# A change to a kernel

A Trainium2 kernel in Tile for eight cores. Each change is traced through the code before it is run; then its result is given, and at the end why.

## The inputs

From the reference program:

~~~python
kernel_name = 'mk_sandwich_d1_jaxref_r8_5c4851'
_drawn_inputs = setup_float32
def setup_float32(seed: int=0):
    np.random.seed(seed)
    _w = jnp.asarray
    def _L0_attn_setup():
        import jax, jax.numpy as jnp
        import numpy as np
        B, L, IN_DIM = (4, 256, 128)
        H, D = (16, 64)
        OUT_DIM = 128
        key = jax.random.key(0)
        k1, k2, k3 = jax.random.split(key, 3)
        inputs = jax.random.normal(k1, (B, L, IN_DIM), dtype=jnp.float32)
        W_qkv = jax.random.normal(k2, (IN_DIM, 3 * H * D), dtype=jnp.float32) * IN_DIM ** (-0.5)
        W_out = jax.random.normal(k3, (H * D, OUT_DIM), dtype=jnp.float32) * (H * D) ** (-0.5)
        return {'inputs': inputs, 'W_qkv': W_qkv, 'W_out': W_out}
    _L0_attn_in = _L0_attn_setup()
    def _L0_ffn_setup():
        import jax, jax.numpy as jnp
        import numpy as np
        D_MODEL = 128
        D_FF = 512
        N_EXPERTS = 8
        INIT_SCALE = 0.1
        def _trunc_normal(key, shape, std):
            return std * jax.random.truncated_normal(key, -2.0, 2.0, shape, dtype=jnp.float32)
        key = jax.random.key(0)
        ks = jax.random.split(key, 5)
        x = jax.random.normal(ks[0], (4, 128, D_MODEL), dtype=jnp.float32)
        router_W = _trunc_normal(ks[1], (D_MODEL, N_EXPERTS), INIT_SCALE / np.sqrt(D_MODEL))
        router_b = jnp.zeros((N_EXPERTS,), dtype=jnp.float32)
        W1 = _trunc_normal(ks[2], (N_EXPERTS, D_MODEL, D_FF), INIT_SCALE / np.sqrt(D_MODEL))
        b1 = jnp.zeros((N_EXPERTS, D_FF), dtype=jnp.float32)
        W2 = _trunc_normal(ks[3], (N_EXPERTS, D_FF, D_MODEL), INIT_SCALE / np.sqrt(D_FF))
        b2 = jnp.zeros((N_EXPERTS, D_MODEL), dtype=jnp.float32)
        return {'x': x, 'router_W': router_W, 'router_b': router_b, 'W1': W1, 'b1': b1, 'W2': W2, 'b2': b2}
    _L0_ffn_in = _L0_ffn_setup()
    _d = {'L0_attn_inputs': _L0_attn_in['inputs'], 'L0_attn_W_qkv': _L0_attn_in['W_qkv'], 'L0_attn_W_out': _L0_attn_in['W_out'], 'L0_ffn_router_W': _L0_ffn_in['router_W'], 'L0_ffn_router_b': _L0_ffn_in['router_b'], 'L0_ffn_W1': _L0_ffn_in['W1'], 'L0_ffn_b1': _L0_ffn_in['b1'], 'L0_ffn_W2': _L0_ffn_in['W2'], 'L0_ffn_b2': _L0_ffn_in['b2']}
    _x0 = _d['L0_attn_inputs']
    _d['L0_attn_inputs'] = jax.random.normal(jax.random.fold_in(jax.random.key(0), 1), (2, 1024, 128), dtype=_x0.dtype)
    del _x0
    return _d
def setup_float32(seed=0):
    import zlib
    import numpy as np
    out = dict(_drawn_inputs(seed))
    spreads = {'L0_ffn_router_b': (0.0, 0.1), 'L0_ffn_b1': (0.0, 0.1), 'L0_ffn_b2': (0.0, 0.1)}
    factors = {}
    for name, (base, spread) in spreads.items():
        noise = np.random.default_rng([zlib.crc32(name.encode()), seed]).standard_normal(out[name].shape)
        drawn = base * np.exp(spread * noise) if base else spread * noise
        out[name] = jnp.asarray(drawn.astype(out[name].dtype))
    for name, factor in factors.items():
        out[name] = (out[name] * factor).astype(out[name].dtype)
    return out
def setup_inputs():
    return {k: jnp.asarray(v).astype(jnp.bfloat16) for k, v in setup_float32(0).items()}
~~~

## The kernel

This version passes the check below.

~~~python
from contextlib import ExitStack
from concourse import mybir
import concourse.bass as bass
from concourse.masks import make_identity
F32 = mybir.dt.float32
F16 = mybir.dt.float16
BF = mybir.dt.bfloat16
U32 = mybir.dt.uint32
AF = mybir.ActivationFunctionType
ALU = mybir.AluOpType
GROUPS = [list(range(8))]
BANK = 2048
def input_shard_spec():
    return {"L0_attn_inputs": (None, ("core_a", "core_b", "hbm"), None)}
def kernel(tc, ins, outs):
    nc = tc.nc
    x = ins["L0_attn_inputs"]
    wqkv = ins["L0_attn_W_qkv"]
    wout = ins["L0_attn_W_out"]
    rw = ins["L0_ffn_router_W"]
    rb = ins["L0_ffn_router_b"]
    w1 = ins["L0_ffn_W1"]
    b1 = ins["L0_ffn_b1"]
    w2 = ins["L0_ffn_W2"]
    b2 = ins["L0_ffn_b2"]
    out = outs[0]
    with ExitStack() as es:
        cst = es.enter_context(tc.sbuf_pool(name="cst", bufs=1))
        wk = es.enter_context(tc.sbuf_pool(name="wk", bufs=2))
        pP = es.enter_context(tc.sbuf_pool(name="pP", bufs=7))
        ps = es.enter_context(tc.psum_pool(name="ps", bufs=1))
        turn = {"S": 0, "M": 0, "z": 0}
        places = {"S": (0, 2), "M": (6, 7), "z": (0, 1, 2), "O": (4,)}
        def psum(kind, shape, dtype, name):
            n = turn.get(kind, 0)
            turn[kind] = n + 1
            spots = places[kind]
            return ps.tile(shape, dtype, name=f"{name}_{n}", offset=BANK * spots[n % len(spots)])
        xs = cst.tile([128, 2, 128], BF, name="xs")
        nc.sync.dma_start(out=xs[:], in_=x[:, :, :].rearrange("b p d -> p b d"))
        nc.scalar.preload_act_table_set("natural_log_exp_and_others")
        wq = cst.tile([128, 3, 128], BF, name="wq")
        pid = nc.sync.partition_id()
        nc.sync.dma_start(
            out=wq[:],
            in_=wqkv[:, :].rearrange("d (t c) -> d t c", t=3)[:, :, bass.ds(pid * 128, 128)],
        )
        eps = cst.tile([128, 1], F32, name="eps")
        nc.vector.memset(eps[:], 1e-5)
        ident = cst.tile([128, 128], F16, name="ident")
        make_identity(nc, ident[:])
        identf = cst.tile([128, 128], F32, name="identf")
        make_identity(nc, identf[:])
        V = cst.tile([128, 16, 2, 65], F16, name="V")
        nc.gpsimd.memset(V[:, :, :, 64:65], 1.0)
        iota8 = cst.tile([128, 8], F32, name="iota8")
        nc.gpsimd.iota(iota8[:], pattern=[[1, 8]], base=0, channel_multiplier=0, allow_small_or_imprecise_dtypes=True)
        def rstd_of(var, tag):
            r = wk.tile([128, 1], F32, name="r" + tag)
            lnv = wk.tile([128, 1], F32, name="lnv" + tag)
            nc.scalar.activation(lnv[:], var, AF.Ln, bias=eps[:])
            nc.scalar.activation(r[:], lnv[:], AF.Exp, scale=-0.5)
            return r
        def stats(src, tag, pool=None):
            st = wk.tile([128, 6], F32, name="st" + tag)
            mv = (pool or wk).tile([128, 2], F32, name="mv" + tag)
            nc.vector.bn_stats(st[:], src)
            nc.vector.bn_aggr(mv[:], st[:])
            return mv
        XT = [cst.tile([128, 8, 128], F16, name=f"XT{b}") for b in range(2)]
        OT = [cst.tile([128, 8, 128], F16, name=f"OT{b}") for b in range(2)]
        ORx = [cst.tile([128, 8, 128], F16, name=f"OR{b}") for b in range(2)]
        OUTB = [cst.tile([128, 128], BF, name=f"OUTB{b}") for b in range(2)]
        OUTG = [cst.tile([128, 8, 128], BF, name=f"OUTG{b}") for b in range(2)]
        cc = es.enter_context(tc.collective(
            replica_groups=GROUPS,
            shared_outs=[t[:] for t in XT + ORx + OUTG], sems=6))
        def send(k, dst, src, **pat):
            inc = cc.remote_dma_broadcast_einops(dst[:], src[:], remote_sem=cc.sems[k], **pat)
            cc.wait_inc(cc.sems[k], inc, acquire=[dst[:]])
        mvx = []
        for b in range(2):
            mv = stats(xs[:, b, :], f"x{b}", cst)
            mvx.append(mv)
            r = rstd_of(mv[:, 1:2], "x")
            xn = wk.tile([128, 128], F16, name="xn")
            nc.vector.tensor_scalar(xn[:], xs[:, b, :], mv[:, 0:1], r[:], ALU.subtract, ALU.mult)
            pt = psum("M", [128, 128], F16, "pt")
            nc.tensor.transpose(pt[:], xn[:], ident[:])
            xnT = cst.tile([128, 128], F16, name=f"xnT{b}")
            nc.vector.tensor_copy(xnT[:], pt[:])
            send(b, XT[b], xnT, repeat="R p c -> S p R c")
        xf32 = []
        xc32 = []
        for b in range(2):
            t = cst.tile([128, 128], F32, name=f"xf32_{b}")
            nc.gpsimd.tensor_copy(t[:], xs[:, b, :])
            xf32.append(t)
            t = cst.tile([128, 128], F32, name=f"xc32_{b}")
            nc.gpsimd.tensor_scalar(t[:], xs[:, b, :], mvx[b][:, 0:1], None, ALU.subtract)
            xc32.append(t)
        wo = cst.tile([128, 8, 128], BF, name="wo")
        w1s = cst.tile([128, 8, 128, 4], BF, name="w1s")
        w2s = cst.tile([128, 8, 4, 128], BF, name="w2s")
        b1r = cst.tile([128, 128, 4], BF, name="b1r")
        b2r = cst.tile([128, 128], BF, name="b2r")
        sel = cst.tile([128, 8, 128], BF, name="sel")
        nc.gpsimd.memset(b1r[:], 0.0)
        nc.gpsimd.memset(b2r[:], 0.0)
        nc.gpsimd.memset(sel[:], 1.0)
        nc.gpsimd.affine_select(out=sel[:], in_=sel[:], pattern=[[-1, 8], [0, 128]], compare_op=ALU.is_equal, fill=0.0, base=0, channel_multiplier=1)
        b1c = cst.tile([128, 4, 8], F32, name="b1c")
        identb = cst.tile([8, 8], BF, name="identb")
        rwb = cst.tile([128, 8], BF, name="rwb")
        rwf = cst.tile([128, 8], F32, name="rwf")
        rbb = cst.tile([128, 8], BF, name="rbb")
        def load_weights():
            gate = cst.tile([1, 1], F16, name="gate")
            g = nc.sync.dma_start(out=gate[:], in_=XT[1][0:1, 0, 0:1])
            loads = [
                (wo[:], wout[:, :].rearrange("(r p) n -> p r n", p=128)),
                (rwb[:], rw[:, :]),
                (rbb[:], rb[:].unsqueeze(0).to_broadcast([128, 8])),
                (b1r[0:8, :, :], b1[:, :].rearrange("e (p c) -> e p c", c=4)),
                (b2r[0:8, :], b2[:, :]),
            ]
            for e in range(0, 8, 4):
                loads.append((w1s[:, e:e + 4, :, :], w1[e:e + 4, :, :].rearrange("e d (p c) -> d e p c", c=4)))
            for e in range(0, 8, 4):
                loads.append((w2s[:, e:e + 4, :, :], w2[e:e + 4, :, :].rearrange("e (p c) n -> p e c n", c=4)))
            with tc.issue_after(g.ins):
                for dst, src in loads:
                    nc.sync.dma_start(out=dst, in_=src)
            nc.vector.tensor_copy(rwf[:], rwb[:])
            nc.vector.tensor_copy(identb[:], ident[0:8, 0:8])
        def prep_b1():
            pb = psum("M", [128, 4, 8], BF, "pb")
            for c in range(4):
                nc.tensor.transpose(pb[:, c, :], b1r[0:8, :, c], identb[:])
            nc.vector.tensor_copy(b1c[:], pb[:])
        KT = [[cst.tile([128, 512], F16, name=f"KT{b}{c}") for c in range(2)] for b in range(2)]
        QT = [[cst.tile([128, 512], F16, name=f"QT{b}{c}") for c in range(2)] for b in range(2)]
        RC = cst.tile([128, 4, 2, 4], F32, name="RC")
        def proj(b, c, t):
            xc = XT[b][:, 4 * c:4 * c + 4, :].rearrange("p r c -> p (r c)")
            pm = psum("M", [128, 512], F32, "pm")
            nc.tensor.matmul(pm[:], lhsT=wq[:, t, :], rhs=xc, start=True, stop=True)
            nc.vector.tensor_copy((QT, KT)[t][b][c][:], pm[:])
        def proj_first():
            xc = XT[0][:, 0:4, :].rearrange("p r c -> p (r c)")
            parts = []
            for bank, t, lo, hi, eng in ((0, 0, 0, 256, 0), (1, 0, 256, 512, 1), (2, 1, 0, 128, 0), (3, 1, 128, 512, 1)):
                pm = ps.tile([128, 512], F32, name=f"pf{bank}", offset=BANK * bank)
                nc.tensor.matmul(pm[:, 0:hi - lo], lhsT=wq[:, t, :], rhs=xc[:, lo:hi], start=True, stop=True)
                dst = (QT, KT)[t][0][0][:, lo:hi]
                if eng:
                    nc.scalar.copy(dst, pm[:, 0:hi - lo])
                else:
                    nc.vector.tensor_copy(dst, pm[:, 0:hi - lo])
        def projv(b, c):
            pm = psum("M", [128, 4, 128], F32, "pm")
            for t in range(4):
                nc.tensor.matmul(pm[:, t, :], lhsT=XT[b][:, 4 * c + t, :], rhs=wq[:, 2, :], start=True, stop=True)
            blk = 8 * b + 4 * c
            nc.vector.tensor_copy(V[:, blk:blk + 4, :, 0:64], pm[:].rearrange("p t (h e) -> p t h e", h=2))
        steps = []
        for b in range(2):
            for c in range(2):
                js = list(range(4 * c + 4))
                packs = [[(j, 128 * max(0, j - 4 * c))] for j in js[:-2]] + [[(js[-2], 0), (js[-1], 256)]]
                if (b, c) == (1, 1):
                    packs = [packs[i] for i in (0, 4, 5, 6, 1, 2, 3)]
                for i, pk in enumerate(packs):
                    steps.append((b, c, pk, i == 0, i == len(packs) - 1))
        Pt = {}
        otile = {}
        def scores(k):
            b, c, pk, first, last = steps[k]
            s = psum("S", [128, 2, 512], F32, "s")
            for j, col in pk:
                n = 512 - 128 * max(0, j - 4 * c)
                for h in range(2):
                    nc.tensor.matmul(
                        s[:, h, col:col + n],
                        lhsT=KT[b][j // 4][64 * h:64 * h + 64, 128 * (j % 4):128 * (j % 4) + 128],
                        rhs=QT[b][c][64 * h:64 * h + 64, 512 - n:512],
                        start=True, stop=True)
            lo = pk[0][1]
            hi = pk[-1][1] + 512 - 128 * max(0, pk[-1][0] - 4 * c)
            P = pP.tile([128, 2, 512], F16, name="P", tag="P")
            nc.scalar.activation(P[:, :, lo:hi], s[:, :, lo:hi], AF.Exp, scale=0.125)
            for j, col in pk:
                if j >= 4 * c:
                    dg = P[:, :, col:col + 128]
                    nc.gpsimd.affine_select(out=dg, in_=dg, pattern=[[0, 2], [1, 128]], compare_op=ALU.is_ge, fill=0.0, base=0, channel_multiplier=-1)
            Pt[k] = P
        def values(k):
            b, c, pk, first, last = steps[k]
            if first:
                otile[b, c] = psum("O", [128, 2, 512], F32, "o")
            o = otile[b, c]
            P = Pt.pop(k)
            for j, col in pk:
                q0 = max(0, j - 4 * c)
                order = list(range(q0 + 1, 4)) + [q0] if j >= 4 * c else list(range(4))
                for h in range(2):
                    for i, qb in enumerate(order):
                        nc.tensor.matmul(
                            o[:, h, 65 * qb:65 * qb + 65],
                            lhsT=P[:, h, col + 128 * (qb - q0):col + 128 * (qb - q0) + 128],
                            rhs=V[:, 8 * b + j, h, :],
                            start=(j == 0 and i == 0), stop=(last and j == pk[-1][0]), skip_group_check=True)
        onorm = {}
        def normalise(b, c):
            o = otile[b, c]
            oo = o[:, :, 0:260].rearrange("p h (q e) -> p h q e", e=65)
            rc = RC[:, 2 * b + c, :, :]
            nc.vector.reciprocal(rc, oo[:, :, :, 64])
            on = wk.tile([128, 4, 2, 64], F16, name="on")
            for q in range(0, 4, 2):
                nc.vector.tensor_tensor(
                    on[:, q:q + 2, :, :].rearrange("p q h e -> p h q e"), oo[:, :, q:q + 2, 0:64],
                    rc[:, :, q:q + 2].unsqueeze(3).to_broadcast([128, 2, 2, 64]), ALU.mult)
            onorm[b, c] = on
        def flip(b, c):
            on = onorm.pop((b, c))
            pt = psum("M", [128, 4, 128], F16, "ptO")
            for q in range(4):
                nc.tensor.transpose(pt[:, q, :], on[:, q, :, :].rearrange("p h e -> p (h e)"), ident[:])
            nc.vector.tensor_copy(OT[b][:, 4 * c:4 * c + 4, :], pt[:])
        def exchange(b):
            send(2 + b, ORx[b], OT[b], rearrange="R p S c -> S p R c")
        F = {}
        def small(name):
            return wk.tile([128, 1], F32, name=name)
        def front1(b):
            a = psum("M", [128, 128], F32, "a")
            for r in range(8):
                nc.tensor.matmul(a[:], lhsT=ORx[b][:, r, :], rhs=wo[:, r, :], start=(r == 0), stop=(r == 7))
            mva = stats(a[:], "a")
            junk = wk.tile([128, 128], F32, name="junk")
            cov = small("cov")
            nc.vector.scalar_tensor_tensor(junk[:], a[:], 1.0 / 64, xc32[b][:], ALU.mult, ALU.mult, accum_out=cov[:])
            F[b] = dict(a=a, mva=mva, cov=cov, acc=None, h={}, y={})
        def front2(b):
            F[b]["ra"] = rstd_of(F[b]["mva"][:, 1:2], "a")
        def front3(b):
            f = F[b]
            tv = small("tv")
            nc.vector.tensor_scalar(tv[:], f["mva"][:, 1:2], f["ra"][:], f["cov"][:], ALU.mult, ALU.add)
            vu = small("vu")
            nc.vector.tensor_scalar(vu[:], tv[:], f["ra"][:], mvx[b][:, 1:2], ALU.mult, ALU.add)
            f["vu"] = vu
        def front4(b):
            F[b]["ru"] = rstd_of(F[b]["vu"][:], "u")
        def front5(b):
            f = F[b]
            u = wk.tile([128, 128], F32, name="u")
            nc.vector.scalar_tensor_tensor(u[:], f["a"][:], f["ra"][:], xf32[b][:], ALU.mult, ALU.add)
            mr = small("mr")
            nc.vector.tensor_tensor(mr[:], f["mva"][:, 0:1], f["ra"][:], ALU.mult)
            mu = small("mu")
            nc.vector.tensor_tensor(mu[:], mr[:], mvx[b][:, 0:1], ALU.add)
            x2 = wk.tile([128, 128], F32, name="x2")
            nc.gpsimd.tensor_scalar(x2[:], u[:], mr[:], None, ALU.subtract)
            f.update(u=u, mu=mu, x2=x2)
        def front6(b):
            f = F[b]
            xf = wk.tile([128, 128], F32, name="xf")
            nc.vector.tensor_scalar(xf[:], f["u"][:], f["mu"][:], f["ru"][:], ALU.subtract, ALU.mult)
            f["xf"] = xf
        def front7(b):
            f = F[b]
            pt = psum("M", [128, 128], F32, "ptx")
            nc.tensor.transpose(pt[:], f["xf"][:], identf[:])
            xT16 = wk.tile([128, 128], BF, name="xT16")
            nc.vector.tensor_copy(xT16[:], pt[:])
            xT32 = wk.tile([128, 128], F32, name="xT32")
            nc.vector.tensor_copy(xT32[:], pt[:])
            f.update(xT16=xT16, xT32=xT32)
        def router1(b):
            f = F[b]
            pl = psum("M", [128, 8], F32, "pl")
            nc.tensor.matmul(pl[:], lhsT=f["xT32"][:], rhs=rwf[:], start=True, stop=True)
            lg = wk.tile([128, 8], F32, name="lg")
            nc.vector.tensor_tensor(lg[:], pl[:], rbb[:], ALU.add)
            mx = wk.tile([128, 8], F32, name="mx")
            nc.vector.max(out=mx[:], in_=lg[:])
            nmx = small("nmx")
            nc.vector.tensor_scalar(nmx[:], mx[:, 0:1], -1.0, None, ALU.mult)
            ix = wk.tile([128, 8], U32, name="ix")
            nc.vector.max_index(ix[:], mx[:], lg[:])
            f.update(lg=lg, nmx=nmx, ix=ix)
        def router2(b):
            f = F[b]
            ex = wk.tile([128, 8], F32, name="ex")
            sm = small("sm")
            nc.scalar.activation(ex[:], f["lg"][:], AF.Exp, bias=f["nmx"][:], accum_out=sm[:])
            f["sm"] = sm
        def router3(b):
            f = F[b]
            ixf = small("ixf")
            nc.vector.tensor_copy(ixf[:], f["ix"][:, 0:1])
            g = small("g")
            nc.vector.reciprocal(g[:], f["sm"][:])
            gt = wk.tile([128, 8], F32, name="gt")
            nc.vector.tensor_scalar(gt[:], iota8[:], ixf[:], g[:], ALU.is_equal, ALU.mult)
            f["gt"] = gt
        ON_DVE = (1, 3)
        BY_CHUNK = (2, 5)
        def up_bias(b, e):
            f = F[b]
            z = psum("z", [128, 4, 128], F32, "z")
            if e not in BY_CHUNK:
                for c in range(4):
                    nc.tensor.matmul(z[:, c, :], lhsT=b1r[:, :, c], rhs=sel[:, e, :], start=(c == 0), stop=False, skip_group_check=True)
            f["h"][e] = z
        def up(b, e):
            f = F[b]
            if e not in f["h"]:
                up_bias(b, e)
            z = f["h"][e]
            for c in range(4):
                nc.tensor.matmul(z[:, c, :], lhsT=w1s[:, e, :, c], rhs=f["xT16"][:], start=(e in BY_CHUNK and c == 0), stop=(c == 3), skip_group_check=True)
        def relu(b, e):
            z = F[b]["h"][e]
            hT = wk.tile([128, 4, 128], BF, name="hT", tag="hT", bufs=6)
            if e in ON_DVE:
                nc.vector.tensor_scalar(hT[:], z[:], 0.0, None, ALU.max)
            elif e in BY_CHUNK:
                for c in range(4):
                    nc.scalar.activation(hT[:, c, :], z[:, c, :], AF.Relu, bias=b1c[:, c, e:e + 1])
            else:
                nc.scalar.activation(hT[:], z[:], AF.Relu)
            F[b]["h"][e] = hT
        def down(b, e):
            f = F[b]
            k = e // 3
            if e % 3 == 0:
                n = min(3, 8 - e)
                f["y"][k] = ps.tile([128, 3, 128], F32, name=f"y{b}{k}", offset=BANK * (3 + k))
                for i in range(n):
                    nc.tensor.matmul(f["y"][k][:, i, :], lhsT=sel[:, e + i, :], rhs=b2r[:], start=(i == 0), stop=False, skip_group_check=True)
            yv = f["y"][k][:, e % 3, :]
            hT = f["h"].pop(e)
            for c in range(4):
                nc.tensor.matmul(yv, lhsT=hT[:, c, :], rhs=w2s[:, e, c, :], start=False, stop=(c == 3), skip_group_check=True)
        def gather_y(b, e):
            f = F[b]
            gt = f["gt"]
            yv = f["y"][e // 3][:, e % 3, :]
            nacc = wk.tile([128, 128], F32, name="acc", tag="acc", bufs=2)
            if f["acc"] is None:
                nc.vector.tensor_scalar(nacc[:], yv, gt[:, e:e + 1], None, ALU.mult)
            else:
                nc.vector.scalar_tensor_tensor(nacc[:], yv, gt[:, e:e + 1], f["acc"][:], ALU.mult, ALU.add)
            f["acc"] = nacc
        def back1(b):
            F[b]["mvf"] = stats(F[b]["acc"][:], "f")
        def back2(b):
            F[b]["rf"] = rstd_of(F[b]["mvf"][:, 1:2], "f")
        def back3(b):
            f = F[b]
            t = wk.tile([128, 128], F32, name="t")
            nc.vector.tensor_scalar(t[:], f["acc"][:], f["mvf"][:, 0:1], f["rf"][:], ALU.subtract, ALU.mult)
            nc.vector.tensor_tensor(OUTB[b][:], t[:], f["x2"][:], ALU.add)
            send(4 + b, OUTG[b], OUTB[b], repeat="R p c -> S p R c")
            nc.sync.dma_start(out=out[b, :, :].rearrange("(r p) d -> p r d", p=128), in_=OUTG[b][:])
        load_weights()
        ET = mybir.EngineType
        es.enter_context(tc.manual_schedule(engines={ET.PE, ET.Activation, ET.DVE}))
        proj_first()
        extra = {
            0: [lambda: projv(0, 0), lambda: proj(0, 1, 0)],
            2: [lambda: proj(0, 1, 1)],
            4: [lambda: projv(0, 1)],
            5: [lambda: proj(1, 0, 1)],
            6: [lambda: proj(1, 0, 0)],
            8: [lambda: projv(1, 0)],
            9: [lambda: proj(1, 1, 1)],
            11: [lambda: proj(1, 1, 0)],
            12: [lambda: projv(1, 1)],
            14: [prep_b1],
            16: [lambda: front1(0)],
            17: [lambda: front2(0), lambda: front3(0)],
            18: [lambda: front4(0), lambda: front5(0), lambda: front6(0)],
        }
        nsteps = len(steps)
        pend = []
        waiting = []
        def retire(k):
            b, c, _, first, last = steps[k]
            values(k)
            if last:
                normalise(b, c)
                pend.append((k + (4 if c else 6), b, c))
        def flip_due(k):
            if pend and pend[0][0] <= k:
                _, b, c = pend.pop(0)
                flip(b, c)
                if c == 1:
                    exchange(b)
        for k in range(nsteps):
            scores(k)
            for fn in extra.get(k, ()):
                fn()
            waiting.append(k)
            n = 0
            while waiting and waiting[0] <= k - (4 if steps[waiting[0]][3] and waiting[0] else 2) and n < 2:
                retire(waiting.pop(0))
                n += 1
            flip_due(k)
        flip_due(18)
        retire(18)
        front7(0)
        retire(19)
        up(0, 0)
        relu(0, 0)
        up(0, 1)
        router1(0)
        router2(0)
        up(0, 2)
        flip_due(1000)
        relu(0, 1)
        relu(0, 2)
        router3(0)
        down(0, 0)
        up(0, 3)
        relu(0, 3)
        down(0, 1)
        up(0, 4)
        relu(0, 4)
        gather_y(0, 0)
        front1(1)
        down(0, 2)
        up(0, 5)
        front2(1)
        relu(0, 5)
        gather_y(0, 1)
        front3(1)
        down(0, 3)
        up(0, 6)
        front4(1)
        relu(0, 6)
        front5(1)
        gather_y(0, 2)
        down(0, 4)
        up(0, 7)
        relu(0, 7)
        gather_y(0, 3)
        front6(1)
        down(0, 5)
        up_bias(1, 0)
        gather_y(0, 4)
        front7(1)
        gather_y(0, 5)
        up(1, 0)
        relu(1, 0)
        down(0, 6)
        router1(1)
        up(1, 1)
        relu(1, 1)
        router2(1)
        up(1, 2)
        relu(1, 2)
        router3(1)
        down(0, 7)
        gather_y(0, 6)
        gather_y(0, 7)
        down(1, 0)
        up(1, 3)
        back1(0)
        relu(1, 3)
        down(1, 1)
        up(1, 4)
        back2(0)
        relu(1, 4)
        gather_y(1, 0)
        back3(0)
        down(1, 2)
        up(1, 5)
        relu(1, 5)
        gather_y(1, 1)
        gather_y(1, 2)
        down(1, 3)
        up(1, 6)
        relu(1, 6)
        down(1, 4)
        up(1, 7)
        relu(1, 7)
        down(1, 5)
        gather_y(1, 3)
        gather_y(1, 4)
        gather_y(1, 5)
        down(1, 6)
        down(1, 7)
        gather_y(1, 6)
        gather_y(1, 7)
        back1(1)
        back2(1)
        back3(1)
~~~

## The check

Each version is built for the chip and then run in the instruction-level simulator with its race detector on. The run must end, and the outputs must be finite and agree with the reference within bounds. A version can fail by a data race, a semaphore race, a deadlock, NaN or inf, wrong values, a read of memory that it has not written, or a refusal by the build. The simulator fills memory that was never written with NaN and refuses most reads of bytes that still belong to an earlier tile. Tile gives a tile its slot at its first write; tiles of one tag take their slots in the order in which the code first writes them, while other ready work may be reordered; a deadlock over slots is found when the kernel is built. The race detector takes semaphore waits and drains, with what follows from them, as order. Queue order serves between TensorE's matmuls and transposes, except in the row-tile case below; on another engine it does not order a compute instruction's write after an earlier compute instruction's read, whatever the distance. It also counts as data races, when nothing orders them, two engines on one PSUM bank and 32-partition quadrant, reads included; two matmuls from different row tiles of one tiling mode into one bank and quadrant; and two Pool instructions in which different Q7 cores both read or both write the same 16 partitions, the cores being counted from each operand's start partition. A wait on an engine's compute instruction covers its earlier compute instructions. Most reads of SBUF or PSUM bytes last written under another tensor's name are refused, padding included.

## Change 1, to the kernel above

~~~diff
--- before.py
+++ after.py
@@ -71,7 +71,7 @@
         OT = [cst.tile([128, 8, 128], F16, name=f"OT{b}") for b in range(2)]
         ORx = [cst.tile([128, 8, 128], F16, name=f"OR{b}") for b in range(2)]
         OUTB = [cst.tile([128, 128], BF, name=f"OUTB{b}") for b in range(2)]
-        OUTG = [cst.tile([128, 8, 128], BF, name=f"OUTG{b}") for b in range(2)]
+        OUTG = [cst.tile([64, 8, 2, 128], BF, name=f"OUTG{b}") for b in range(2)]
         cc = es.enter_context(tc.collective(
             replica_groups=GROUPS,
             shared_outs=[t[:] for t in XT + ORx + OUTG], sems=6))
@@ -307,7 +307,7 @@
             nc.vector.tensor_scalar(gt[:], iota8[:], ixf[:], g[:], ALU.is_equal, ALU.mult)
             f["gt"] = gt
         ON_DVE = (1, 3)
-        BY_CHUNK = (2, 5)
+        BY_CHUNK = (2, 4, 6)
         def up_bias(b, e):
             f = F[b]
             z = psum("z", [128, 4, 128], F32, "z")
@@ -335,21 +335,21 @@
             F[b]["h"][e] = hT
         def down(b, e):
             f = F[b]
-            k = e // 3
-            if e % 3 == 0:
-                n = min(3, 8 - e)
+            k = e % 3
+            if e < 3:
+                n = 3 if k < 2 else 2
                 f["y"][k] = ps.tile([128, 3, 128], F32, name=f"y{b}{k}", offset=BANK * (3 + k))
                 for i in range(n):
-                    nc.tensor.matmul(f["y"][k][:, i, :], lhsT=sel[:, e + i, :], rhs=b2r[:], start=(i == 0), stop=False, skip_group_check=True)
-            yv = f["y"][k][:, e % 3, :]
+                    nc.tensor.matmul(f["y"][k][:, i, :], lhsT=sel[:, e + 3 * i, :], rhs=b2r[:], start=(i == 0), stop=False, skip_group_check=True)
+            yv = f["y"][k][:, e // 3, :]
             hT = f["h"].pop(e)
             for c in range(4):
                 nc.tensor.matmul(yv, lhsT=hT[:, c, :], rhs=w2s[:, e, c, :], start=False, stop=(c == 3), skip_group_check=True)
         def gather_y(b, e):
             f = F[b]
             gt = f["gt"]
-            yv = f["y"][e // 3][:, e % 3, :]
-            nacc = wk.tile([128, 128], F32, name="acc", tag="acc", bufs=2)
+            yv = f["y"][e % 3][:, e // 3, :]
+            nacc = wk.tile([128, 128], F32, name="acc", tag=f"acc{b}", bufs=2)
             if f["acc"] is None:
                 nc.vector.tensor_scalar(nacc[:], yv, gt[:, e:e + 1], None, ALU.mult)
             else:
@@ -364,15 +364,15 @@
             t = wk.tile([128, 128], F32, name="t")
             nc.vector.tensor_scalar(t[:], f["acc"][:], f["mvf"][:, 0:1], f["rf"][:], ALU.subtract, ALU.mult)
             nc.vector.tensor_tensor(OUTB[b][:], t[:], f["x2"][:], ALU.add)
-            send(4 + b, OUTG[b], OUTB[b], repeat="R p c -> S p R c")
-            nc.sync.dma_start(out=out[b, :, :].rearrange("(r p) d -> p r d", p=128), in_=OUTG[b][:])
+            send(4 + b, OUTG[b], OUTB[b], repeat="R (q t) c -> S q R t c", sizes={"t": 2})
+            nc.sync.dma_start(out=out[b, :, :].rearrange("(r q t) d -> q r (t d)", q=64, t=2), in_=OUTG[b][:].rearrange("q r t d -> q r (t d)"))
         load_weights()
         ET = mybir.EngineType
         es.enter_context(tc.manual_schedule(engines={ET.PE, ET.Activation, ET.DVE}))
         proj_first()
         extra = {
-            0: [lambda: projv(0, 0), lambda: proj(0, 1, 0)],
-            2: [lambda: proj(0, 1, 1)],
+            1: [lambda: proj(0, 1, 0), lambda: projv(0, 0)],
+            3: [lambda: proj(0, 1, 1)],
             4: [lambda: projv(0, 1)],
             5: [lambda: proj(1, 0, 1)],
             6: [lambda: proj(1, 0, 0)],
@@ -429,12 +429,12 @@
         relu(0, 3)
         down(0, 1)
         up(0, 4)
-        relu(0, 4)
         gather_y(0, 0)
         front1(1)
+        relu(0, 4)
+        front2(1)
         down(0, 2)
         up(0, 5)
-        front2(1)
         relu(0, 5)
         gather_y(0, 1)
         front3(1)
@@ -449,52 +449,52 @@
         relu(0, 7)
         gather_y(0, 3)
         front6(1)
+        up_bias(1, 0)
         down(0, 5)
-        up_bias(1, 0)
+        front7(1)
         gather_y(0, 4)
-        front7(1)
         gather_y(0, 5)
         up(1, 0)
         relu(1, 0)
-        down(0, 6)
         router1(1)
         up(1, 1)
         relu(1, 1)
         router2(1)
+        down(0, 6)
         up(1, 2)
         relu(1, 2)
         router3(1)
         down(0, 7)
         gather_y(0, 6)
-        gather_y(0, 7)
         down(1, 0)
         up(1, 3)
-        back1(0)
+        gather_y(0, 7)
         relu(1, 3)
         down(1, 1)
+        back1(0)
         up(1, 4)
+        gather_y(1, 0)
         back2(0)
         relu(1, 4)
-        gather_y(1, 0)
+        gather_y(1, 1)
         back3(0)
         down(1, 2)
         up(1, 5)
         relu(1, 5)
-        gather_y(1, 1)
         gather_y(1, 2)
         down(1, 3)
         up(1, 6)
         relu(1, 6)
+        gather_y(1, 3)
         down(1, 4)
         up(1, 7)
         relu(1, 7)
+        gather_y(1, 4)
         down(1, 5)
-        gather_y(1, 3)
-        gather_y(1, 4)
         gather_y(1, 5)
         down(1, 6)
+        gather_y(1, 6)
         down(1, 7)
-        gather_y(1, 6)
         gather_y(1, 7)
         back1(1)
         back2(1)
~~~

### Trace

1. Hunks in order.
 - `OUTG` becomes `[64, 8, 2, 128]` BF.
 - `BY_CHUNK` goes from (2, 5) to (2, 4, 6).
 - `down`/`gather_y` index y by `e % 3`, slot `e // 3`, banks 3..5.
 - Tag `acc` splits into `acc0`/`acc1`.
 - The last send uses `"R (q t) c -> S q R t c"` with t=2, and the output DMA follows that layout (semaphores 4 and 5).
 - The first projections move from steps 0 and 2 to 1 and 3 (M banks 6, 7).
 - The tail reorders relu, front2, front7, up_bias, down, gather_y and back1.

2. `OUTG` size. Per partition it was 8·128·2 = 2048 B and is now 8·2·128·2 = 4096 B, twice, so +4096 B. The acc split adds two 512 B slots. The large tiles (`w1s` 8192, `w2s` 8192, `V` 4160, a few 2048 tiles, seven `P` of 2048) stay far below the roughly 208 KiB usable. Space is no issue.

3. `BY_CHUNK`. For e=4 and e=6 `up_bias` skips the bias matmuls, and `up` issues c=0 with `start=(e in BY_CHUNK and c == 0)`. This clears the whole bank's bits; c=1..3 then overwrite their clear columns. `relu` adds `b1c[:, c, e:e + 1]`, a [128,1] F32 column written by `prep_b1` at k=14 for all eight experts. For e=5 the bias now comes from `b1r` and `sel[:, 5, :]` with start at c=0, and `up` accumulates with start False. Each expert gets its bias once. `ON_DVE` (1, 3) stays disjoint from the new set.

4. y layout. For e=0, k=0 and n=3, the bias rows are sel 0, 3, 6. For e=1: 1, 4, 7. For e=2, n=2: 2, 5. `down(0,3)` writes y[0] slot 1, where sel 3 seeded; `down(0,7)` writes y[1] slot 2, seeded by 7; `down(0,5)` writes y[2] slot 1. `gather_y` reads the same `e % 3`, `e // 3`. The first bias has `start=(i == 0)`; later ones find clear bits and overwrite, and every down then accumulates on set bits. The sums are right.

5. Are banks 4 and 5 free at `down(0,1)` and `down(0,2)`? The last o tile covers banks 4 and 5, and its last read is `normalise(1,1)` inside `retire(19)`, written before `up(0,0)`. Bank 3 belonged to S tiles whose last Exp is in `scores(19)`, also earlier. The wait therefore points backward.

6. Are the banks free for b=1? y00 holds 0, 3, 6; `gather_y(0,6)` stands directly before `down(1,0)`. y01 holds 1, 4, 7; `gather_y(0,7)` stands after `up(1,3)` and before `down(1,1)`. y02 holds 2, 5; `gather_y(0,5)` is long before `down(1,2)`. With PE, Activation and DVE in code order, no new tile precedes the last reader of the old one. A cycle would need the opposite order.

7. PE writes one slot of a y bank while DVE reads another, e.g. `down(0,3)` against `gather_y(0,1)`, or `down(1,3)` against `gather_y(1,0)`. The PSUM rule is per bank × quadrant, so disjoint columns would still collide. Both accesses go through one tile, and same-bank pairs of two engines in one tensor are serialized with a semaphore.

8. z rotation. Index e for b=0 and 8+e for b=1, bank index mod 3. `up(0,4)` takes bank 1 after `relu(0,1)`. `up_bias(1,0)` is index 8, bank 2, whose earlier owner is index 5, read by `relu(0,5)`. `up(1,1)` index 9, bank 0: `relu(0,6)` is before it. `up(1,2)` index 10, bank 1: `relu(0,7)` is before it. `up(1,7)` index 15, bank 0: index 12 is (1,4), relu done. All close.

9. hT has 6 slots. The widest point is after `relu(1,1)`: (0,6), (0,7), (1,0), (1,1), four live. `relu(1,1)` is allocation 9 and would reuse allocation 3, consumed by `down(0,3)`. Enough.

10. gather after down: (0,0) follows `down(0,0)`; (0,4) and (0,5) follow `down(0,5)`; (0,6) follows `down(0,7)`; (1,0) and (1,1) follow `down(1,1)`; (1,2) follows `down(1,2)`; (1,3) to (1,7) each follow their own down. Does `gather_y(1,0)`/`(1,1)` overwrite the acc that `back3(0)` still reads? The tag is `acc{b}`, so b=1 uses other slots. Within a batch, the third allocation reuses the first, whose only reader was the second. `back1(0)` follows `gather_y(0,7)`.

11. front chain and M banks. `front1(1)` now precedes `relu(0,4)`; it needs `ORx[1]`, sent from `flip_due(1000)`. Between `front1(1)` and the last read of its `a` in `front5(1)` no M tile is allocated. `front2(1)` follows its stats. `front7(1)` follows `front6(1)`, `up(1,0)` follows `front7(1)`, and `router1(1)` follows as well.

12. Projections. Steps: (0,0) is k=0..2, (0,1) is 3..9. `QT[0][1]` is written at k=1 and first read by `scores(3)`. `KT[0][1]` is written at k=3 and first read for j=4 at `scores(7)`. V blocks 0..3 are written at k=1; `retire(0)` happens at k=2. M allocation count is unchanged by k=4, so bank parity later is the same.

13. Output send. Source `OUTB` row 2q+t of rank r must land in `OUTG[q, r, t, :]`. The output DMA reads `q r (t d)` into rows r·128 + 2q + t, 512 contiguous bytes for each q and r, so the index arithmetic agrees with the old `(r p)`. It sits on `OUTG` after the wait with `acquire=[dst[:]]`, and semaphores 4 and 5 keep one use each.

14. Does (q t) split the source partitions into two dims? The Trainium skill states that a DMA queue takes the partition from dim 0 only, and later steps of whole partitions mis-address. Here q steps two partitions and t one, contiguous and in order, so the source is the plain [128, 128] walk, while the destination has q on dim 0 and t inside the row. That is legal if the helper keeps the pair merged or splits it into separate DMAs. How the helper lowers `sizes` is not printed; nothing printed forces the illegal form.

15. Weighing. Banks, slots, indices and order all close. The riskiest new access is the send of step 14, with a chance of a refusal or misplacement; on the printed lines it closes by the contiguous order of `(q t)`. The riskiest bank reuse closes at `gather_y(0,7)` before `down(1,1)`. The forecast is a pass.

Verdict before the run: it passes the check (chance of passing: 77 in 100).

### Result

The version passed the check.

## Why change 1 passed

A near version deadlocked:

~~~text
concourse.bass_interp.DeadlockException: Deadlock detected!
Tile acc_946 (needed by I-947, InstTensorScalarPtr from kernel.py::356) is waiting for a slot of tag 'acc' (without tag= or offset=, a tile's tag is its name) of pool 'wk' (bufs=2); all of that tag's slots are held by acc_914, acc_935.
If the tiles on a line above must be live at the same time, raise bufs= for their tag or give some of them another tag.
Core 0, ins I-949, InstTensorScalarPtr from kernel.py::365 deadlocked waiting for instruction I-947, InstTensorScalarPtr from kernel.py::356 to start in instruction I-949
[cut]
~~~

From that version to this one:

~~~diff
--- before.py
+++ after.py
@@ -350,5 +350,5 @@
             gt = f["gt"]
             yv = f["y"][e % 3][:, e // 3, :]
-            nacc = wk.tile([128, 128], F32, name="acc", tag="acc", bufs=2)
+            nacc = wk.tile([128, 128], F32, name="acc", tag=f"acc{b}", bufs=2)
             if f["acc"] is None:
                 nc.vector.tensor_scalar(nacc[:], yv, gt[:, e:e + 1], None, ALU.mult)
~~~

The change moves `gather_y(1, 0)` ahead of `back2(0)` and `gather_y(1, 1)` ahead of `back3(0)`. `back3(0)` still reads `f["acc"]`, the tile that `gather_y(0, 7)` wrote, so that slot stays held across both gathers.

With the one tag `acc` and `bufs=2`, `gather_y(0, 7)` holds one slot and `gather_y(1, 0)` the other. `gather_y(1, 1)` needs a third tile, while it also reads that of `gather_y(1, 0)`. The near version's message says this: `acc_946`, needed by I-947, waits while `acc_914` and `acc_935` hold both slots, and I-949 waits for I-947 to start. Line 356 is the `scalar_tensor_tensor` of `gather_y` and line 365 the first instruction of `back3`, so by code order these are `gather_y(1, 1)` and the `back3(0)` read of `f["acc"]`. Both run on VectorE, whose order `tc.manual_schedule` fixes, so the release comes behind the waiter.

`tag=f"acc{b}"` breaks the cycle: batch 1 rotates through `acc1`, where each third tile takes a slot whose only reader was the second gather, and `acc0` gets no tile after `gather_y(0, 7)`. In the kernel before the change, `back3(0)` stood ahead of `gather_y(1, 1)`, so two shared slots sufficed. The deciding rule, that a tile holds its slot under one tag until its last read, comes from the message and the code.

The trace in hindsight. The forecast was right. Step 10 decided it: "the tag is `acc{b}`, so b=1 uses other slots". It asked about an overwrite, whereas the near version's failure is a slot deadlock; the same line closes both.

Step 7 is false in one example: "PE writes one slot of a y bank while DVE reads another, e.g. `down(0,3)` against `gather_y(0,1)`". The first writes `y[0]` in bank 3 and the second reads `y[1]` in bank 4. Its other pair, `down(1,3)` and `gather_y(1,0)`, does share bank 3.

Step 14 rested on the unprinted lowering of `sizes`. The pass settles that doubt for the simulator; on a chip it is not run.

To carry over. When accumulation steps of one batch are moved ahead of the last read of another batch's accumulator on an engine under `tc.manual_schedule`, count the tiles of their shared tag that are live at each new write against `bufs`.
